# Cross-attention with a second four-token attention, output projection and residual

A Trainium2 kernel in Tile, and a series of changes to it. Each change is traced through the code, then its result is given.

The kernel works through 16 batches, and every second batch projects queries for a pair: TensorE forms `q_ps`, sync-queue DMAs move the pieces into `qT` by head, and `through_wk` folds in the key weights so that scores come straight from `enc`. A `setup` pool first holds weights from which `m` and `v2` are made for the four-token branch; it closes before `late`, `small` and `main` open and take over its bytes. Scores lie with keys on partitions, so the softmax maximum is taken across partitions by VectorE transposes, ScalarE applies the exponential, and a column of ones in `vs` gives the sums. PSUM is split into three two-bank slots (`ps2`) and two one-bank slots (`ps1`). Semaphores are generated from tile accesses, a tag's slots are handed out in code order, and NoSync edges hold the `after_one` and `after_two` matmuls behind the first score product.

## The reference

~~~python
import numpy as np
import jax
import jax.numpy as jnp
def _softmax(x, axis=-1):
    return jax.nn.softmax(x, axis=axis)
def _gelu(x):
    return jax.nn.gelu(x, approximate=True)
def _silu(x):
    return jax.nn.silu(x)
def _sigmoid(x):
    return jax.nn.sigmoid(x)
def _layernorm(x, axis=-1, eps=1e-05):
    m = jnp.mean(x, axis=axis, keepdims=True)
    v = jnp.var(x, axis=axis, keepdims=True)
    return (x - m) / jnp.sqrt(v + eps)
def _scatter_add(tgt, idx, src, axis=0):
    return tgt.at[idx].add(src)
def _segment_sum(src, seg, n):
    return jax.ops.segment_sum(src, seg, n)
kernel_name = 'mk_xattn_seq_d1_seqx_r2_59d396'
def setup_inputs(seed: int=0):
    np.random.seed(seed)
    _w = jnp.asarray
    def _rec_inputs():
        import jax
        import jax.numpy as jnp
        _rk = jax.random.key(seed)
        x = -0.0001548 + 1 * jax.random.normal(jax.random.fold_in(_rk, 1), (16, 100, 640), jnp.float32)
        _lenS = 100 - jax.random.randint(jax.random.fold_in(_rk, 7), (16,), 0, max(1, 100 // 4) + 1, jnp.int32)
        _lenS2 = 722 - jax.random.randint(jax.random.fold_in(_rk, 8), (16,), 0, max(1, 722 // 4) + 1, jnp.int32)
        _ctx_768P = jax.random.normal(jax.random.fold_in(_rk, 11), (16, 16, 384), jnp.float32)
        _ctx_768c = jax.random.dirichlet(jax.random.fold_in(_rk, 511), 0.3 * jnp.ones((16,), jnp.float32), (16, 722))
        _ctx_768t = jnp.einsum('bsk,bkd->bsd', _ctx_768c, _ctx_768P)
        _ctx_768t = _ctx_768t * jax.lax.rsqrt(jnp.mean(jnp.square(_ctx_768t)) + 1e-12) * 0.953939
        ctx_768 = 0.00141353 + 0.998943 * (_ctx_768t + 0.3 * jax.random.normal(jax.random.fold_in(_rk, 611), (16, 722, 384), jnp.float32))
        return (x, ctx_768)
    x, ctx_768 = _rec_inputs()
    def _L0_xattn_setup():
        import jax, jax.numpy as jnp
        import numpy as np
        HEADS = 8
        NUM_TOKENS = 4
        CROSS_ATTENTION_DIM = 384
        def _mha(q, k, v, heads=HEADS):
            B, Sq, H = q.shape
            Sk = k.shape[1]
            d = H // heads
            qh = q.reshape(B, Sq, heads, d).transpose(0, 2, 1, 3)
            kh = k.reshape(B, Sk, heads, d).transpose(0, 2, 1, 3)
            vh = v.reshape(B, Sk, heads, d).transpose(0, 2, 1, 3)
            scores = jnp.einsum('bhqd,bhkd->bhqk', qh, kh) * jnp.asarray(d, q.dtype) ** (-0.5)
            probs = jax.nn.softmax(scores, axis=-1)
            out = jnp.einsum('bhqk,bhkd->bhqd', probs, vh)
            return out.transpose(0, 2, 1, 3).reshape(B, Sq, H)
        key = jax.random.key(seed)
        ks = jax.random.split(key, 10)
        B, S, H, CAD, T = (4, 512, 640, CROSS_ATTENTION_DIM, NUM_TOKENS)
        sc = 0.02
        return {'hidden_states': jax.random.normal(ks[0], (B, S, H), jnp.float32), 'encoder_hidden_states': jax.random.normal(ks[1], (B, 77 + T, CAD), jnp.float32), 'Wq': jax.random.normal(ks[2], (H, H), jnp.float32) * sc, 'Wk': jax.random.normal(ks[3], (CAD, H), jnp.float32) * sc, 'Wv': jax.random.normal(ks[4], (CAD, H), jnp.float32) * sc, 'Wq_ca': jax.random.normal(ks[5], (T, H), jnp.float32) * sc, 'Wk_ca': jax.random.normal(ks[6], (CAD, H), jnp.float32) * sc, 'Wv_ca': jax.random.normal(ks[7], (CAD, H), jnp.float32) * sc, 'Wout': jax.random.normal(ks[8], (H, H), jnp.float32) * sc, 'b_out': jnp.zeros((H,), jnp.float32)}
    _L0_xattn_all = _L0_xattn_setup()
    _L0_xattn_in = {k: v for k, v in _L0_xattn_all.items() if k in ('Wq', 'Wk', 'Wv', 'Wq_ca', 'Wk_ca', 'Wv_ca', 'Wout', 'b_out')}
    del _L0_xattn_all
    return {'x': x, 'ctx_768': ctx_768, 'L0_xattn_Wq': _L0_xattn_in['Wq'], 'L0_xattn_Wk': _L0_xattn_in['Wk'], 'L0_xattn_Wv': _L0_xattn_in['Wv'], 'L0_xattn_Wq_ca': _L0_xattn_in['Wq_ca'], 'L0_xattn_Wk_ca': _L0_xattn_in['Wk_ca'], 'L0_xattn_Wv_ca': _L0_xattn_in['Wv_ca'], 'L0_xattn_Wout': _L0_xattn_in['Wout'], 'L0_xattn_b_out': _L0_xattn_in['b_out']}
def reference(x, ctx_768, L0_xattn_Wq, L0_xattn_Wk, L0_xattn_Wv, L0_xattn_Wq_ca, L0_xattn_Wk_ca, L0_xattn_Wv_ca, L0_xattn_Wout, L0_xattn_b_out):
    import jax
    import jax.numpy as jnp
    def _L0_xattn_ref(hidden_states, encoder_hidden_states, Wq, Wk, Wv, Wq_ca, Wk_ca, Wv_ca, Wout, b_out):
        import jax, jax.numpy as jnp
        import numpy as np
        HEADS = 8
        NUM_TOKENS = 4
        CROSS_ATTENTION_DIM = 384
        def _mha(q, k, v, heads=HEADS):
            B, Sq, H = q.shape
            Sk = k.shape[1]
            d = H // heads
            qh = q.reshape(B, Sq, heads, d).transpose(0, 2, 1, 3)
            kh = k.reshape(B, Sk, heads, d).transpose(0, 2, 1, 3)
            vh = v.reshape(B, Sk, heads, d).transpose(0, 2, 1, 3)
            scores = jnp.einsum('bhqd,bhkd->bhqk', qh, kh) * jnp.asarray(d, q.dtype) ** (-0.5)
            probs = jax.nn.softmax(scores, axis=-1)
            out = jnp.einsum('bhqk,bhkd->bhqd', probs, vh)
            return out.transpose(0, 2, 1, 3).reshape(B, Sq, H)
        residual = hidden_states
        unet_size = residual.shape[1]
        end_pos = encoder_hidden_states.shape[1] - NUM_TOKENS
        enc = encoder_hidden_states[:, :end_pos, :]
        ca = encoder_hidden_states[:, end_pos:, :]
        query = hidden_states @ Wq
        keyt = enc @ Wk
        valt = enc @ Wv
        hs = _mha(query, keyt, valt)
        ca_q1 = jnp.einsum('btc,th->bch', ca, Wq_ca)
        indices = np.linspace(0, CROSS_ATTENTION_DIM - 1, unet_size).astype(np.int64)
        ca_q1 = ca_q1[:, indices, :]
        ca_hs1 = _mha(ca_q1, residual, residual)
        ca_q2 = ca_hs1 @ Wq
        ca_k2 = ca @ Wk_ca
        ca_v2 = ca @ Wv_ca
        ca_hs2 = _mha(ca_q2, ca_k2, ca_v2)
        out = hs + ca_hs2
        out = out @ Wout + b_out
        out = out + residual
        return out
    x = _L0_xattn_ref(x, ctx_768, L0_xattn_Wq, L0_xattn_Wk, L0_xattn_Wv, L0_xattn_Wq_ca, L0_xattn_Wk_ca, L0_xattn_Wv_ca, L0_xattn_Wout, L0_xattn_b_out)
    return x
_drawn_inputs = setup_inputs
def setup_inputs(seed=0):
    import zlib
    import numpy as np
    out = dict(_drawn_inputs(seed))
    spreads = {'L0_xattn_b_out': (0.0, 0.1)}
    factors = {'L0_xattn_Wq': 8.0, 'L0_xattn_Wk': 8.0, 'L0_xattn_Wq_ca': 8.0, 'L0_xattn_Wk_ca': 8.0}
    for name, (base, spread) in spreads.items():
        noise = np.random.default_rng([zlib.crc32(name.encode()), seed]).standard_normal(out[name].shape)
        drawn = base * np.exp(spread * noise) if base else spread * noise
        out[name] = jnp.asarray(drawn.astype(out[name].dtype))
    for name, factor in factors.items():
        out[name] = (out[name] * factor).astype(out[name].dtype)
    return out
~~~

## The kernel

This version passes the check below.

~~~python
from contextlib import ExitStack
import concourse.bass as bass
import concourse.tile as tile
from concourse import mybir
from concourse.masks import make_identity
from concourse._compat import with_exitstack
F32 = mybir.dt.float32
AF = mybir.ActivationFunctionType
ALU = mybir.AluOpType
AX = mybir.AxisListType
PSUM = bass.MemoryType.PSUM
B, S, H = 16, 100, 640
NH, D = 8, 80
CAD, T = 384, 4
SK = 722 - T
P = 128
HC = H // P
CC = CAD // P
KC = [(k, min(P, SK - k)) for k in range(0, SK, P)]
ROWS = NH * S
NB = ROWS // 32
OC = [(r, min(P, B * S - r)) for r in range(0, B * S, P)]
HT = NH * T
SCALE = float(D) ** -0.5
LOW = -3.0e38
HEADS = [range(c * P // D, ((c + 1) * P - 1) // D + 1) for c in range(HC)]
NHC = max(len(r) for r in HEADS)
PIECES = []
for h in range(NH):
    lo = h * D
    while lo < (h + 1) * D:
        c = lo // P
        hi = min((h + 1) * D, (c + 1) * P)
        PIECES.append((h, c, lo - h * D, lo - c * P, hi - lo))
        lo = hi
@with_exitstack
def kernel_body(
    ctx: ExitStack,
    tc: tile.TileContext,
    x: bass.AP,
    xt: bass.AP,
    enct: bass.AP,
    cat: bass.AP,
    cas: bass.AP,
    wq: bass.AP,
    wqt: bass.AP,
    wkt: bass.AP,
    wv: bass.AP,
    wqcat: bass.AP,
    wkca: bass.AP,
    wvca: bass.AP,
    wout: bass.AP,
    bout: bass.AP,
    out: bass.AP,
):
    nc = tc.nc
    const = ctx.enter_context(tc.tile_pool(name="const", bufs=1))
    inp = ctx.enter_context(tc.tile_pool(name="inp", bufs=2))
    qpool = ctx.enter_context(tc.tile_pool(name="qpool", bufs=1))
    ps2 = ctx.enter_context(tc.tile_pool(name="ps2", bufs=3, space=PSUM))
    ps1 = ctx.enter_context(tc.tile_pool(name="ps1", bufs=2, space=PSUM))
    def psum2(name):
        return ps2.tile([P, 2, 512], F32, tag="ps2", name=name)
    def psum1(name):
        return ps1.tile([P, 512], F32, tag="ps1", name=name)
    def load_x(p):
        xT = inp.tile([P, 2, HC, S], F32, tag="xT", name=f"xT_{p}")
        nc.sync.dma_start(
            out=xT, in_=xt[2 * p : 2 * p + 2].rearrange("b p c s -> p b c s")
        )
        return xT
    def load_enc(b):
        enc = inp.tile([P, CC, SK], F32, tag="enc", name=f"enc_{b}")
        nc.sync.dma_start(out=enc, in_=enct[b])
        return enc
    wq_sb = const.tile([P, HC, H], F32, name="wq_sb")
    xT = load_x(0)
    for c in range(HC):
        nc.scalar.dma_start(out=wq_sb[:, c], in_=wq[c * P : (c + 1) * P])
    wkt_sb = const.tile([D, NH, CAD], F32, name="wkt_sb")
    wv_sb = const.tile([P, CC, H], F32, name="wv_sb")
    wout_sb = const.tile([P, HC, H], F32, name="wout_sb")
    bias = const.tile([P, H], F32, name="bias")
    wca = const.tile([P, HC, NH, T], F32, name="wca")
    nc.gpsimd.memset(wca, 0.0)
    ident = const.tile([P, P], F32, name="ident")
    make_identity(nc, ident)
    mask = const.tile([P, NH], F32, name="mask")
    nc.vector.tensor_reduce(
        mask, ident.rearrange("p (b h t) -> p h b t", b=4, h=NH), AX.XY, ALU.add
    )
    hmask = const.tile([P, HC, NHC], F32, name="hmask")
    nc.gpsimd.memset(hmask, 1.0)
    for c in range(HC):
        first = c * P - HEADS[c][0] * D
        nc.gpsimd.affine_select(
            out=hmask[:, c], in_=hmask[:, c], compare_op=ALU.is_ge, fill=0.0,
            base=first, pattern=[[-D, NHC]], channel_multiplier=1,
        )
        nc.gpsimd.affine_select(
            out=hmask[:, c], in_=hmask[:, c], compare_op=ALU.is_ge, fill=0.0,
            base=D - 1 - first, pattern=[[D, NHC]], channel_multiplier=-1,
        )
    p2pads = []
    for j in range(4):
        p2 = const.tile([S, P], F32, name=f"p2pad_{j}")
        nc.gpsimd.memset(p2, 0.0)
        p2pads.append(p2)
    m = const.tile([P, HC, B, HT], F32, name="m")
    v2 = const.tile([P, B // 4, H], F32, name="v2")
    e1 = const.tile([P, ROWS], F32, name="e1")
    nc.gpsimd.memset(e1[96:, :], LOW)
    ys = []
    for j in range(2):
        y = const.tile([S, NH, HT + 1], F32, name=f"y_{j}")
        nc.gpsimd.memset(y[:, :, HT:], 1.0)
        ys.append(y)
    moved = []
    after_one, after_two = [], []
    def project(p, xT):
        qT = qpool.tile([D, NH, 2, S], F32, tag="qT", name=f"qT_{p}")
        def product(q_ps, n, c):
            nc.tensor.matmul(
                q_ps.rearrange("p (j s) -> p j s", j=2),
                wq_sb[:, c, n * P : (n + 1) * P],
                xT[:, :, c, :],
                start=(c == 0),
                stop=(c == HC - 1),
            )
        def to_heads(q_ps, n):
            qc = qpool.tile([P, 2, S], F32, tag="qc", name=f"qc_{p}_{n}", bufs=2)
            nc.vector.tensor_copy(qc.rearrange("p j s -> p (j s)"), q_ps)
            for h, c, r, s, k in PIECES:
                if c == n:
                    moved.append(
                        nc.sync.dma_start(out=qT[r : r + k, h], in_=qc[s : s + k])
                    )
        if p == 0:
            two = [psum2(f"q_ps_{i}") for i in range(2)]
            q_pss = [t[:, i, : 2 * S] for t in two for i in range(2)]
            q_pss.append(psum1("q_ps_4")[:, : 2 * S])
            for c in range(HC):
                for n in range(HC):
                    product(q_pss[n], n, c)
            for n in range(HC):
                to_heads(q_pss[n], n)
        else:
            for n in range(HC):
                q_ps = psum1(f"q_ps_{p}_{n}")[:, : 2 * S]
                for c in range(HC):
                    product(q_ps, n, c)
                to_heads(q_ps, n)
        g_ps = psum1(f"g_ps_{p}")
        for c in range(HC):
            nc.tensor.matmul(
                g_ps[:HT, : 2 * S].rearrange("p (j s) -> p j s", j=2),
                wca[:, c].rearrange("p h t -> p (h t)"),
                xT[:, :, c, :],
                start=(c == 0),
                stop=(c == HC - 1),
            )
        g = qpool.tile([HT, 2, S], F32, tag="g", name=f"g_{p}", bufs=2)
        nc.scalar.copy(g.rearrange("p j s -> p (j s)"), g_ps[:HT, : 2 * S])
        return qT, g
    def through_wk(p, qT):
        qks = [
            qpool.tile([P, CC, ROWS], F32, tag="qk", name=f"qk_{2 * p + j}", bufs=3)
            for j in range(2)
        ]
        for c in range(CC):
            for g in range(2):
                k_ps = psum2(f"qk_ps_{p}_{c}_{g}")
                for i in range(4):
                    nc.tensor.matmul(
                        k_ps[:, i // 2, (i % 2) * 2 * S : (i % 2 + 1) * 2 * S],
                        wkt_sb[:, 4 * g + i, c * P : (c + 1) * P],
                        qT[:, 4 * g + i].rearrange("d j s -> d (j s)"),
                        start=True,
                        stop=True,
                    )
                k_v = k_ps[:, :, : 4 * S].rearrange("p u (v j s) -> p u v j s", v=2, j=2)
                for j in range(2):
                    nc.scalar.copy(
                        qks[j][:, c, 4 * g * S : 4 * (g + 1) * S].rearrange(
                            "p (u v s) -> p u v s", u=2, v=2
                        ),
                        k_v[:, :, :, j, :],
                    )
        return qks
    with tc.tile_pool(name="setup", bufs=1) as setup:
        wqt_sb = setup.tile([D, NH, H], F32, name="wqt_sb")
        wvca_sb = setup.tile([P, CC, H], F32, name="wvca_sb")
        cat_sb = setup.tile([P, CC, B * T], F32, name="cat_sb")
        va = setup.tile([B * T, H], F32, name="va")
        rowss = [
            setup.tile([B * T, 4, NH, T], F32, name=f"rows_{i}") for i in range(B // 4)
        ]
        k2T = setup.tile([D, NH, B * T], F32, name="k2T")
        wkca_sb = setup.tile([P, CC, H], F32, name="wkca_sb")
        nc.scalar.dma_start(out=cat_sb, in_=cat.rearrange("p c b t -> p c (b t)"))
        nc.scalar.dma_start(out=wkca_sb, in_=wkca.rearrange("(c p) n -> p c n", p=P))
        nc.scalar.dma_start(out=wkt_sb, in_=wkt.rearrange("(h d) c -> d h c", d=D))
        for h, c, r, s, k in PIECES:
            nc.gpsimd.dma_start(
                out=wca[s : s + k, c, h, :], in_=wqcat[h * D + r : h * D + r + k, :]
            )
        qT, g = project(0, xT)
        enc = load_enc(0)
        nc.scalar.dma_start(out=wqt_sb, in_=wqt.rearrange("(h d) r -> d h r", d=D))
        nc.scalar.dma_start(out=wvca_sb, in_=wvca.rearrange("(c p) n -> p c n", p=P))
        nc.scalar.dma_start(out=wv_sb, in_=wv.rearrange("(c p) n -> p c n", p=P))
        nc.gpsimd.dma_start(out=bias, in_=bout[0].partition_broadcast(P))
        nc.scalar.dma_start(out=wout_sb, in_=wout.rearrange("(c p) n -> p c n", p=P))
        k2_ps = psum1("k2_ps")
        for h in range(NH):
            for c in range(CC):
                nc.tensor.matmul(
                    k2_ps[:D, h * B * T : (h + 1) * B * T],
                    wkca_sb[:, c, h * D : (h + 1) * D],
                    cat_sb[:, c, :],
                    start=(c == 0),
                    stop=(c == CC - 1),
                )
        nc.vector.tensor_copy(k2T.rearrange("d h n -> d (h n)"), k2_ps[:D, :])
        for c in range(HC):
            m_ps = psum1(f"m_ps_{c}")
            for h in range(NH):
                after_one.append(nc.tensor.matmul(
                    m_ps[:, h * B * T : (h + 1) * B * T],
                    wqt_sb[:, h, c * P : (c + 1) * P],
                    k2T[:, h, :],
                    start=True,
                    stop=True,
                ))
            nc.vector.tensor_copy(
                m[:, c].rearrange("p b (h t) -> p h b t", h=NH),
                m_ps.rearrange("p (h b t) -> p h b t", h=NH, b=B),
            )
        qks = through_wk(0, qT)
        for n in range(2):
            va_ps = psum1(f"va_ps_{n}")
            for c in range(CC):
                after_two.append(nc.tensor.matmul(
                    va_ps[: B * T, : H // 2],
                    cat_sb[:, c, :],
                    wvca_sb[:, c, n * (H // 2) : (n + 1) * (H // 2)],
                    start=(c == 0),
                    stop=(c == CC - 1),
                ))
            nc.scalar.copy(
                va[:, n * (H // 2) : (n + 1) * (H // 2)], va_ps[: B * T, : H // 2]
            )
        for g4 in range(B // 4):
            rows = rowss[g4]
            nc.gpsimd.tensor_copy(
                rows,
                ident[: B * T, g4 * 4 * T : (g4 + 1) * 4 * T]
                .rearrange("p (b t) -> p b t", t=T)
                .unsqueeze(2)
                .to_broadcast([B * T, 4, NH, T]),
            )
            for n in range(2):
                v_ps = psum1(f"v2_ps_{g4}_{n}")
                after_two.append(nc.tensor.matmul(
                    v_ps[:, : 4 * D],
                    rows.rearrange("p b h t -> p (b h t)"),
                    va[:, n * 4 * D : (n + 1) * 4 * D],
                    start=True,
                    stop=True,
                ))
                nc.vector.tensor_tensor(
                    v2[:, g4, n * 4 * D : (n + 1) * 4 * D].rearrange(
                        "p (h d) -> p h d", d=D
                    ),
                    v_ps[:, : 4 * D].rearrange("p (h d) -> p h d", d=D),
                    mask[:, 4 * n : 4 * n + 4].unsqueeze(2).to_broadcast([P, 4, D]),
                    ALU.mult,
                )
    late = ctx.enter_context(tc.tile_pool(name="late", bufs=1, reuse_waits="tile"))
    small = ctx.enter_context(tc.tile_pool(name="small", bufs=2, reuse_waits="tile"))
    main = ctx.enter_context(tc.tile_pool(name="main", bufs=1, reuse_waits="tile"))
    def token_queries(b):
        ca = small.tile([HT, S], F32, tag="ca", name=f"ca_{b}")
        nc.sync.dma_start(
            out=ca, in_=cas[b].unsqueeze(0).to_broadcast([NH, T, S])
        )
        cad = main.tile([HT, NH, S], F32, tag="cad", name=f"cad_{b}")
        nc.gpsimd.tensor_tensor(
            cad,
            ca.unsqueeze(1).to_broadcast([HT, NH, S]),
            mask[:HT].unsqueeze(2).to_broadcast([HT, NH, S]),
            ALU.mult,
        )
        m2 = small.tile([P, HC, NHC, HT], F32, tag="m2", name=f"m2_{b}", bufs=1)
        nc.gpsimd.tensor_tensor(
            m2,
            m[:, :, b, :].unsqueeze(2).to_broadcast([P, HC, NHC, HT]),
            hmask.unsqueeze(3).to_broadcast([P, HC, NHC, HT]),
            ALU.mult,
        )
        return cad, m2
    vs = []
    for k, n in KC:
        v = late.tile([n, NH, D + 1], F32, name=f"v_{k}")
        nc.gpsimd.memset(v[:, :, D : D + 1], 1.0)
        vs.append(v)
    def wide(name):
        return main.tile([P, ROWS], F32, tag="wide", name=name, bufs=3)
    def over_partitions(top, name):
        turned = wide(f"turned_{name}").rearrange("p (b k) -> p b k", k=32)
        nc.vector.transpose(turned.rearrange("p b k -> p (b k)"), top)
        quad = small.tile([P, NB], F32, tag="quad", name=f"quad_{name}")
        nc.vector.tensor_reduce(quad, turned, AX.X, ALU.max)
        side = small.tile([32, 4, NB], F32, tag="side", name=f"side_{name}")
        for j in range(4):
            nc.vector.tensor_copy(side[:, j, :], quad[32 * j : 32 * j + 32, :])
        mx = small.tile([P, NB], F32, tag="mx", name=f"mx_{name}")
        for j in range(4):
            nc.vector.tensor_reduce(
                mx[32 * j : 32 * j + 32, :],
                side.rearrange("p q b -> p b q"),
                AX.X,
                ALU.max,
            )
        spread = wide(f"spread_{name}").rearrange("p (b k) -> p b k", k=32)
        nc.vector.tensor_copy(spread, mx.unsqueeze(2).to_broadcast([P, NB, 32]))
        over = wide(f"over_{name}")
        nc.vector.transpose(over, spread.rearrange("p b k -> p (b k)"))
        return over
    class Second:
        def __init__(self, b, xT, g, cad, m2):
            self.b, self.xT, self.g, self.cad, self.m2 = b, xT[:, b % 2], g[:, b % 2], cad, m2
        def softmax1(self):
            b = self.b
            s_ps = psum2(f"s1_ps_{b}")
            for n in range(2):
                nc.tensor.matmul(
                    s_ps[:S, n, : 4 * S],
                    self.g,
                    self.cad[:, 4 * n : 4 * n + 4, :].rearrange("p h s -> p (h s)"),
                    start=True,
                    stop=True,
                )
            nc.scalar.copy(
                e1[:S].rearrange("p (n r) -> p n r", n=2), s_ps[:S, :, : 4 * S]
            )
            over = over_partitions(e1, f"1_{b}")
            nc.vector.tensor_tensor(e1[:S], e1[:S], over[:S], ALU.subtract)
            nc.scalar.activation(e1[:S], e1[:S], AF.Exp, scale=SCALE)
        def values1(self):
            b = self.b
            y_ps = psum1(f"y_ps_{b}")
            for c in range(HC):
                lo, n = HEADS[c][0], len(HEADS[c])
                nc.tensor.matmul(
                    y_ps[:S, lo * HT : (lo + n) * HT],
                    self.xT[:, c, :],
                    self.m2[:, c, :n, :].rearrange("p h k -> p (h k)"),
                    start=(c == 0),
                    stop=(c == HC - 1),
                    skip_group_check=True,
                )
            self.y = ys[b % 2]
            nc.vector.tensor_copy(
                self.y[:, :, :HT],
                y_ps[:S, : NH * HT].rearrange("p (h k) -> p h k", h=NH),
            )
        def softmax2(self):
            b = self.b
            z_ps = psum1(f"z_ps_{b}")
            for h in range(NH):
                nc.tensor.matmul(
                    z_ps[:S, h * (HT + 1) : (h + 1) * (HT + 1)],
                    e1[:S, h * S : (h + 1) * S],
                    self.y[:, h, :],
                    start=True,
                    stop=True,
                )
            z_v = z_ps[:S, : NH * (HT + 1)].rearrange("p (h k) -> p h k", h=NH)
            rz = small.tile([S, NH], F32, tag="rz", name=f"rz_{b}")
            nc.vector.reciprocal(rz.unsqueeze(2), z_v[:, :, HT:])
            z = small.tile([S, NH, HT], F32, tag="z", name=f"z_{b}")
            nc.vector.tensor_tensor(
                z, z_v[:, :, :HT], rz.unsqueeze(2).to_broadcast([S, NH, HT]), ALU.mult
            )
            s2 = small.tile([S, NH, T], F32, tag="s2", name=f"s2_{b}")
            nc.vector.tensor_reduce(
                s2.rearrange("p h t -> p (h t)"),
                z.rearrange("p h k -> p k h"),
                AX.X,
                ALU.add,
            )
            mx = small.tile([S, NH], F32, tag="mx2", name=f"mx2_{b}")
            nc.vector.tensor_reduce(mx, s2, AX.X, ALU.max)
            e = small.tile([S, NH, T], F32, tag="e2", name=f"e2_{b}")
            nc.vector.tensor_tensor(
                e, s2, mx.unsqueeze(2).to_broadcast([S, NH, T]), ALU.subtract
            )
            nc.scalar.activation(e, e, AF.Exp, scale=SCALE)
            sm = small.tile([S, NH], F32, tag="sm2", name=f"sm2_{b}")
            nc.vector.tensor_reduce(sm, e, AX.X, ALU.add)
            nc.vector.reciprocal(sm, sm)
            j = b % 4
            nc.vector.tensor_tensor(
                p2pads[j][:, j * HT : (j + 1) * HT].rearrange("p (h t) -> p h t", t=T),
                e,
                sm.unsqueeze(2).to_broadcast([S, NH, T]),
                ALU.mult,
            )
        def transpose2(self):
            b = self.b
            t_ps = psum1(f"p2t_ps_{b}")
            nc.tensor.transpose(t_ps[:, :S], p2pads[b % 4], ident[:S, :S])
            self.p2T = small.tile([P, S], F32, tag="p2T", name=f"p2T_{b}")
            nc.vector.tensor_copy(self.p2T, t_ps[:, :S])
    hsTs = {}
    def hsT_of(r):
        if r not in hsTs:
            hsTs[r] = late.tile([P, HC, P], F32, tag="hsT", name=f"hsT_{r}", bufs=2)
        return hsTs[r]
    class Last:
        def __init__(self, b, hs, p2T):
            self.b, self.hs, self.p2T = b, hs, p2T
        def transpose(self):
            b, hs = self.b, self.hs
            c_ps = psum2(f"c_ps_{b}")
            for n in range(2):
                nc.tensor.matmul(
                    c_ps[:S, n, : H // 2],
                    self.p2T,
                    v2[:, b // 4, n * (H // 2) : (n + 1) * (H // 2)],
                    start=True,
                    stop=True,
                )
            hs_v = hs.rearrange("p (n f) -> p n f", n=2)
            nc.vector.tensor_tensor(hs_v, c_ps[:S, :, : H // 2], hs_v, ALU.add)
            t_ps = psum1(f"hst_ps_{b}")
            for c in range(HC):
                nc.tensor.transpose(
                    t_ps[:, c * S : (c + 1) * S],
                    hs[:, c * P : (c + 1) * P],
                    ident[:S, :S],
                )
            t_v = t_ps[:, : HC * S].rearrange("p (c s) -> p c s", c=HC)
            lo = b * S
            while lo < (b + 1) * S:
                r = lo // P
                hi = min((b + 1) * S, (r + 1) * P)
                nc.vector.tensor_copy(
                    hsT_of(r)[:, :, lo - r * P : hi - r * P],
                    t_v[:, :, lo - b * S : hi - b * S],
                )
                lo = hi
        def project(self):
            b = self.b
            for r, (lo, n) in enumerate(OC):
                if not b * S < lo + n <= (b + 1) * S:
                    continue
                xn = late.tile([n, H], F32, tag="xn", name=f"xn_{r}", bufs=2)
                nc.sync.dma_start(
                    out=xn, in_=x.rearrange("b s n -> (b s) n")[lo : lo + n]
                )
                nc.gpsimd.tensor_tensor(xn, xn, bias[:n], ALU.add)
                o_ps = psum2(f"o_ps_{r}")
                for c in range(HC):
                    for k in range(2):
                        nc.tensor.matmul(
                            o_ps[:n, k, : H // 2],
                            hsT_of(r)[:, c, :n],
                            wout_sb[:, c, k * (H // 2) : (k + 1) * (H // 2)],
                            start=(c == 0),
                            stop=(c == HC - 1),
                        )
                xv = xn.rearrange("p (n f) -> p n f", n=2)
                nc.vector.tensor_tensor(xv, o_ps[:n, :, : H // 2], xv, ALU.add)
                nc.gpsimd.dma_start(
                    out=out.rearrange("b s n -> (b s) n")[lo : lo + n], in_=xn
                )
    last = None
    tokens = token_queries(0)
    for b in range(B):
        p = b // 2
        second = Second(b, xT, g, *tokens)
        qk, e_in = qks[b % 2], enc
        with tc.issue_after(moved[-1].ins):
            if b % 2 == 0 and b + 2 < B:
                xT_next = load_x(p + 1)
            if b + 1 < B:
                enc = load_enc(b + 1)
        if b + 1 < B:
            tokens = token_queries(b + 1)
        between = [
            [second.softmax1],
            [second.values1],
            [last.transpose] if last else [],
            [last.project] if last else [],
            [],
            [second.softmax2],
        ]
        st = []
        top = wide(f"top_{b}")
        for i, (k, n) in enumerate(KC):
            s_ps = psum2(f"s_ps_{b}_{i}")
            for c in range(CC):
                for n2 in range(2):
                    product = nc.tensor.matmul(
                        s_ps[:n, n2, : 4 * S],
                        e_in[:, c, k : k + n],
                        qk[:, c, n2 * 4 * S : (n2 + 1) * 4 * S],
                        start=(c == 0),
                        stop=(c == CC - 1),
                    )
            if b == 0 and i == 0:
                for held in after_one + after_two:
                    tc.add_manual_dep(
                        held.ins,
                        product.ins.name,
                        mybir.DependencyInfo(
                            mybir.DependencyClass.NoSync, mybir.DependencyReason.DATA
                        ),
                        reason="setup",
                    )
            e = main.tile([n, ROWS], F32, tag="st", name=f"st_{b}_{i}", bufs=len(KC) + 1)
            nc.scalar.copy(
                e.rearrange("p (g r) -> p g r", g=2), s_ps[:n, :, : 4 * S]
            )
            st.append(e)
            if i == 1:
                nc.vector.tensor_tensor(top, st[0], st[1], ALU.max)
            elif i > 1:
                nc.vector.tensor_tensor(top[:n], top[:n], e, ALU.max)
            for stage in between[i]:
                stage()
        over = over_partitions(top, f"{b}")
        if b % 2 == 0 and b + 2 < B:
            qT, g_next = project(p + 1, xT_next)
        elif b + 1 < B:
            xT, g, qks = xT_next, g_next, through_wk(p + 1, qT)
        for i, (k, n) in enumerate(KC):
            v_ps = psum2(f"v_ps_{b}_{i}")
            for c in range(CC):
                for n2 in range(2):
                    nc.tensor.matmul(
                        v_ps[:n, n2, : 4 * D],
                        e_in[:, c, k : k + n],
                        wv_sb[:, c, n2 * 4 * D : (n2 + 1) * 4 * D],
                        start=(c == 0),
                        stop=(c == CC - 1),
                    )
            src = v_ps[:n, :, : 4 * D].rearrange("p g (h d) -> p g h d", d=D)
            dst = vs[i][:, :, :D].rearrange("p (g h) d -> p g h d", g=2)
            if i % 2:
                nc.vector.tensor_copy(dst, src)
            else:
                nc.scalar.copy(dst, src)
            nc.vector.tensor_tensor(st[i], st[i], over[:n], ALU.subtract)
            nc.scalar.activation(st[i], st[i], AF.Exp, scale=SCALE)
        second.transpose2()
        a_ps = psum2(f"a_ps_{b}")
        for h in range(NH):
            for i in range(len(KC)):
                nc.tensor.matmul(
                    a_ps[:S, h // 4, (h % 4) * (D + 1) : (h % 4 + 1) * (D + 1)],
                    st[i][:, h * S : (h + 1) * S],
                    vs[i][:, h, :],
                    start=(i == 0),
                    stop=(i == len(KC) - 1),
                )
        a_v = a_ps[:S, :, : 4 * (D + 1)].rearrange("p g (h e) -> p g h e", e=D + 1)
        rs = small.tile([S, 2, 4], F32, tag="rs", name=f"rs_{b}")
        nc.vector.reciprocal(rs.unsqueeze(3), a_v[:, :, :, D : D + 1])
        hs = late.tile([S, H], F32, tag="hs", name=f"hs_{b}")
        nc.vector.tensor_tensor(
            hs.rearrange("p (g h d) -> p g h d", g=2, h=4),
            a_v[:, :, :, :D],
            rs.unsqueeze(3).to_broadcast([S, 2, 4, D]),
            ALU.mult,
        )
        last = Last(b, hs, second.p2T)
    last.transpose()
    last.project()
def kernel(
    x,
    ctx_768,
    L0_xattn_Wq,
    L0_xattn_Wk,
    L0_xattn_Wv,
    L0_xattn_Wq_ca,
    L0_xattn_Wk_ca,
    L0_xattn_Wv_ca,
    L0_xattn_Wout,
    L0_xattn_b_out,
):
    import numpy as np
    import concourse.bacc as bacc
    from concourse.bass_utils import run_bass_kernel_spmd
    x, ctx = np.asarray(x), np.asarray(ctx_768)
    enc, ca = ctx[:, :SK], ctx[:, SK:]
    picked = np.linspace(0, CAD - 1, S).astype(np.int64)
    arrays = {
        "x": x,
        "xt": x.reshape(B, S, HC, P).transpose(0, 3, 2, 1),
        "enct": enc.reshape(B, SK, CC, P).transpose(0, 3, 2, 1),
        "cat": ca.reshape(B, T, CC, P).transpose(3, 2, 0, 1),
        "cas": ca[:, :, picked],
        "wq": np.asarray(L0_xattn_Wq),
        "wqt": np.asarray(L0_xattn_Wq).T,
        "wkt": np.asarray(L0_xattn_Wk).T,
        "wv": np.asarray(L0_xattn_Wv),
        "wqcat": np.asarray(L0_xattn_Wq_ca).T,
        "wkca": np.asarray(L0_xattn_Wk_ca),
        "wvca": np.asarray(L0_xattn_Wv_ca),
        "wout": np.asarray(L0_xattn_Wout),
        "bout": np.asarray(L0_xattn_b_out).reshape(1, H),
    }
    arrays = {f"in_{n}": np.ascontiguousarray(a) for n, a in arrays.items()}
    nc = bacc.Bacc("TRN2", target_bir_lowering=False, num_devices=1)
    args = [
        nc.dram_tensor(n, a.shape, mybir.dt.from_np(a.dtype), kind="ExternalInput").ap()
        for n, a in arrays.items()
    ]
    args.append(nc.dram_tensor("out_0", (B, S, H), F32, kind="ExternalOutput").ap())
    with tile.TileContext(nc) as tc:
        kernel_body(tc, *args)
    r = run_bass_kernel_spmd(nc, [arrays], core_ids=[0])
    return r.results[0]["out_0"]
~~~

## The check

Each version is built for the chip and then run in the instruction-level simulator with its race detector on. The run must end, and the outputs must be finite and agree with the reference within bounds. A version can fail by a data race (a PSUM bank conflict among them), a semaphore race, a deadlock, NaN or inf, wrong values, a read of memory that it has not written, or a refusal by the build. The simulator fills memory that was never written with NaN and refuses most reads of bytes that still belong to an earlier tile. Tile gives a tile its slot at its first write; tiles of one tag take their slots in the order in which the code first writes them, while other ready work may be reordered; a deadlock over slots is found when the kernel is built.

## Change 1, to the kernel above

~~~diff
--- before.py
+++ after.py
@@ -207,8 +207,8 @@
         qT, g = project(0, xT)
         enc = load_enc(0)
         nc.scalar.dma_start(out=wqt_sb, in_=wqt.rearrange("(h d) r -> d h r", d=D))
+        nc.scalar.dma_start(out=wv_sb, in_=wv.rearrange("(c p) n -> p c n", p=P))
         nc.scalar.dma_start(out=wvca_sb, in_=wvca.rearrange("(c p) n -> p c n", p=P))
-        nc.scalar.dma_start(out=wv_sb, in_=wv.rearrange("(c p) n -> p c n", p=P))
         nc.gpsimd.dma_start(out=bias, in_=bout[0].partition_broadcast(P))
         nc.scalar.dma_start(out=wout_sb, in_=wout.rearrange("(c p) n -> p c n", p=P))
         k2_ps = psum1("k2_ps")
@@ -510,8 +510,8 @@
                         start=(c == 0),
                         stop=(c == CC - 1),
                     )
-            if b == 0 and i == 0:
-                for held in after_one + after_two:
+            if b == 0 and i in (0, 2):
+                for held in after_two if i else after_one:
                     tc.add_manual_dep(
                         held.ins,
                         product.ins.name,
~~~

The change swaps the `wv_sb` and `wvca_sb` loads on the scalar queue and ties the `after_two` matmuls to the third score product of `b == 0` instead of the first, leaving `after_one` at the first. Two things are to be checked: whether `s_ps_0_2` can get its slot without writing bytes that `after_two` still needs, and whether `y_ps_0` can follow the `v2_ps` tiles in tag `ps1`.

`ps2` hands out its three slots in code order: at `b == 0` that is `s_ps_0_0`, `s1_ps_0` (from `between[0]`), `s_ps_0_1`, `s_ps_0_2`. `s1_ps_0` multiplies by `cad_0`, which GpSimd computes from `ca_0`, a DMA target in `small`. `late` needs 28,352 bytes per partition (15,552 for `vs`, 5,120 each for `hsT` and `xn`, 2,560 for `hs`), so `small` starts at 28,352 with tag `ca`. In the closed `setup`, `wqt_sb` and `wvca_sb` fill 28,160 bytes and `cat_sb` the next 768. Both `ca` slots therefore touch `cat_sb`.

The circle closes here. `ca_0` waits for the six `va_ps` matmuls, which read `cat_sb`. They are in `after_two`, held behind the last product of `s_ps_0_2`. `s_ps_0_2` must follow `s1_ps_0` in its tag, `s1_ps_0` needs `cad_0`, and `cad_0` needs `ca_0`.

In `ps1`, `y_ps_0` comes after eight `v2_ps` tiles, all held as well. It is stuck with them, but `s_ps_0_2` neither reads it nor shares its tag, so it adds no second circle.

Verdict: it deadlocks.

Result: the version deadlocked.

~~~text
DeadlockException: Deadlock detected!
  line 623, in kernel: with tile.TileContext(nc) as tc:
~~~

## Change 2, to the kernel above

~~~diff
--- before.py
+++ after.py
@@ -116,7 +116,6 @@
         nc.gpsimd.memset(y[:, :, HT:], 1.0)
         ys.append(y)
     moved = []
-    after_one, after_two = [], []
     def project(p, xT):
         qT = qpool.tile([D, NH, 2, S], F32, tag="qT", name=f"qT_{p}")
         def product(q_ps, n, c):
@@ -190,16 +189,16 @@
     with tc.tile_pool(name="setup", bufs=1) as setup:
         wqt_sb = setup.tile([D, NH, H], F32, name="wqt_sb")
         wvca_sb = setup.tile([P, CC, H], F32, name="wvca_sb")
-        cat_sb = setup.tile([P, CC, B * T], F32, name="cat_sb")
         va = setup.tile([B * T, H], F32, name="va")
         rowss = [
             setup.tile([B * T, 4, NH, T], F32, name=f"rows_{i}") for i in range(B // 4)
         ]
         k2T = setup.tile([D, NH, B * T], F32, name="k2T")
+        cat_sb = setup.tile([P, CC, B * T], F32, name="cat_sb")
         wkca_sb = setup.tile([P, CC, H], F32, name="wkca_sb")
+        nc.scalar.dma_start(out=wkt_sb, in_=wkt.rearrange("(h d) c -> d h c", d=D))
         nc.scalar.dma_start(out=cat_sb, in_=cat.rearrange("p c b t -> p c (b t)"))
         nc.scalar.dma_start(out=wkca_sb, in_=wkca.rearrange("(c p) n -> p c n", p=P))
-        nc.scalar.dma_start(out=wkt_sb, in_=wkt.rearrange("(h d) c -> d h c", d=D))
         for h, c, r, s, k in PIECES:
             nc.gpsimd.dma_start(
                 out=wca[s : s + k, c, h, :], in_=wqcat[h * D + r : h * D + r + k, :]
@@ -207,8 +206,8 @@
         qT, g = project(0, xT)
         enc = load_enc(0)
         nc.scalar.dma_start(out=wqt_sb, in_=wqt.rearrange("(h d) r -> d h r", d=D))
+        nc.scalar.dma_start(out=wv_sb, in_=wv.rearrange("(c p) n -> p c n", p=P))
         nc.scalar.dma_start(out=wvca_sb, in_=wvca.rearrange("(c p) n -> p c n", p=P))
-        nc.scalar.dma_start(out=wv_sb, in_=wv.rearrange("(c p) n -> p c n", p=P))
         nc.gpsimd.dma_start(out=bias, in_=bout[0].partition_broadcast(P))
         nc.scalar.dma_start(out=wout_sb, in_=wout.rearrange("(c p) n -> p c n", p=P))
         k2_ps = psum1("k2_ps")
@@ -225,31 +224,31 @@
         for c in range(HC):
             m_ps = psum1(f"m_ps_{c}")
             for h in range(NH):
-                after_one.append(nc.tensor.matmul(
+                nc.tensor.matmul(
                     m_ps[:, h * B * T : (h + 1) * B * T],
                     wqt_sb[:, h, c * P : (c + 1) * P],
                     k2T[:, h, :],
                     start=True,
                     stop=True,
-                ))
+                )
             nc.vector.tensor_copy(
                 m[:, c].rearrange("p b (h t) -> p h b t", h=NH),
                 m_ps.rearrange("p (h b t) -> p h b t", h=NH, b=B),
             )
         qks = through_wk(0, qT)
-        for n in range(2):
-            va_ps = psum1(f"va_ps_{n}")
-            for c in range(CC):
-                after_two.append(nc.tensor.matmul(
-                    va_ps[: B * T, : H // 2],
+        va_ps = psum2("va_ps")
+        for c in range(CC):
+            for n in range(2):
+                nc.tensor.matmul(
+                    va_ps[: B * T, n, : H // 2],
                     cat_sb[:, c, :],
                     wvca_sb[:, c, n * (H // 2) : (n + 1) * (H // 2)],
                     start=(c == 0),
                     stop=(c == CC - 1),
-                ))
-            nc.scalar.copy(
-                va[:, n * (H // 2) : (n + 1) * (H // 2)], va_ps[: B * T, : H // 2]
-            )
+                )
+        nc.scalar.copy(
+            va.rearrange("p (n f) -> p n f", n=2), va_ps[: B * T, :, : H // 2]
+        )
         for g4 in range(B // 4):
             rows = rowss[g4]
             nc.gpsimd.tensor_copy(
@@ -259,20 +258,20 @@
                 .unsqueeze(2)
                 .to_broadcast([B * T, 4, NH, T]),
             )
+            v_ps = psum2(f"v2_ps_{g4}")
             for n in range(2):
-                v_ps = psum1(f"v2_ps_{g4}_{n}")
-                after_two.append(nc.tensor.matmul(
-                    v_ps[:, : 4 * D],
+                nc.tensor.matmul(
+                    v_ps[:, n, : 4 * D],
                     rows.rearrange("p b h t -> p (b h t)"),
                     va[:, n * 4 * D : (n + 1) * 4 * D],
                     start=True,
                     stop=True,
-                ))
+                )
                 nc.vector.tensor_tensor(
                     v2[:, g4, n * 4 * D : (n + 1) * 4 * D].rearrange(
                         "p (h d) -> p h d", d=D
                     ),
-                    v_ps[:, : 4 * D].rearrange("p (h d) -> p h d", d=D),
+                    v_ps[:, n, : 4 * D].rearrange("p (h d) -> p h d", d=D),
                     mask[:, 4 * n : 4 * n + 4].unsqueeze(2).to_broadcast([P, 4, D]),
                     ALU.mult,
                 )
@@ -416,7 +415,7 @@
     hsTs = {}
     def hsT_of(r):
         if r not in hsTs:
-            hsTs[r] = late.tile([P, HC, P], F32, tag="hsT", name=f"hsT_{r}", bufs=2)
+            hsTs[r] = main.tile([P, HC, P], F32, tag="hsT", name=f"hsT_{r}", bufs=2)
         return hsTs[r]
     class Last:
         def __init__(self, b, hs, p2T):
@@ -456,7 +455,7 @@
             for r, (lo, n) in enumerate(OC):
                 if not b * S < lo + n <= (b + 1) * S:
                     continue
-                xn = late.tile([n, H], F32, tag="xn", name=f"xn_{r}", bufs=2)
+                xn = main.tile([n, H], F32, tag="xn", name=f"xn_{r}", bufs=2)
                 nc.sync.dma_start(
                     out=xn, in_=x.rearrange("b s n -> (b s) n")[lo : lo + n]
                 )
@@ -503,22 +502,12 @@
             s_ps = psum2(f"s_ps_{b}_{i}")
             for c in range(CC):
                 for n2 in range(2):
-                    product = nc.tensor.matmul(
+                    nc.tensor.matmul(
                         s_ps[:n, n2, : 4 * S],
                         e_in[:, c, k : k + n],
                         qk[:, c, n2 * 4 * S : (n2 + 1) * 4 * S],
                         start=(c == 0),
                         stop=(c == CC - 1),
-                    )
-            if b == 0 and i == 0:
-                for held in after_one + after_two:
-                    tc.add_manual_dep(
-                        held.ins,
-                        product.ins.name,
-                        mybir.DependencyInfo(
-                            mybir.DependencyClass.NoSync, mybir.DependencyReason.DATA
-                        ),
-                        reason="setup",
                     )
             e = main.tile([n, ROWS], F32, tag="st", name=f"st_{b}_{i}", bufs=len(KC) + 1)
             nc.scalar.copy(
~~~

The change removes the manual dependencies, reorders setup tiles and scalar-queue loads, moves `va_ps` and `v_ps` to `psum2`, and allocates `hsT` and `xn` from `main`. Two things are to be checked: whether the two interleaved accumulation groups of `va_ps` keep their partial sums apart, and whether `late`, `small` and `main` tiles on the bytes of `setup` are written only after its last readers.

`va_ps` is a `[P, 2, 512]` F32 tile, so index `n` selects a whole 2 KiB bank. The six matmuls alternate between `n` = 0 and `n` = 1, each group with `start` at `c == 0`. By the Trainium skill's page "PSUM — Partial Sum Buffer", a starting matmul clears the written-bits of its own bank only. The start in bank 1 leaves bank 0's bits set, so `c` = 1 and 2 add in both. The scalar copy depends on both groups. Each `v_ps` half is a single product in its own bank.

The readers of `setup` are 24 `k2_ps` matmuls, 40 `m_ps` matmuls, 6 `va_ps` matmuls and 8 into `v_ps`. A tile's release depends on all its accessors, and later tiles on those bytes wait for it.

Those readers need only `setup`, `const` and PSUM data. In `ps2` the order is two `q_ps`, six `qk_ps`, `va_ps`, four `v2_ps`, then `s_ps_0_0`, and those before `s_ps_0_0` are emptied into `qc`, `qk`, `va` and `v2`, never into the new pools. With the manual edges gone, no reader waits for a later score, and every wait resolves. Moving `hsT` and `xn` leaves the pools' sum at 71,296 bytes.

Verdict: it passes the check.

Result: the version passed the check.

## Change 3, on top of change 2

~~~diff
--- before.py
+++ after.py
@@ -115,7 +115,6 @@
         y = const.tile([S, NH, HT + 1], F32, name=f"y_{j}")
         nc.gpsimd.memset(y[:, :, HT:], 1.0)
         ys.append(y)
-    moved = []
     def project(p, xT):
         qT = qpool.tile([D, NH, 2, S], F32, tag="qT", name=f"qT_{p}")
         def product(q_ps, n, c):
@@ -131,9 +130,7 @@
             nc.vector.tensor_copy(qc.rearrange("p j s -> p (j s)"), q_ps)
             for h, c, r, s, k in PIECES:
                 if c == n:
-                    moved.append(
-                        nc.sync.dma_start(out=qT[r : r + k, h], in_=qc[s : s + k])
-                    )
+                    nc.sync.dma_start(out=qT[r : r + k, h], in_=qc[s : s + k])
         if p == 0:
             two = [psum2(f"q_ps_{i}") for i in range(2)]
             q_pss = [t[:, i, : 2 * S] for t in two for i in range(2)]
@@ -187,15 +184,10 @@
                     )
         return qks
     with tc.tile_pool(name="setup", bufs=1) as setup:
+        cat_sb = setup.tile([P, CC, B * T], F32, name="cat_sb")
+        wkca_sb = setup.tile([P, CC, H], F32, name="wkca_sb")
         wqt_sb = setup.tile([D, NH, H], F32, name="wqt_sb")
         wvca_sb = setup.tile([P, CC, H], F32, name="wvca_sb")
-        va = setup.tile([B * T, H], F32, name="va")
-        rowss = [
-            setup.tile([B * T, 4, NH, T], F32, name=f"rows_{i}") for i in range(B // 4)
-        ]
-        k2T = setup.tile([D, NH, B * T], F32, name="k2T")
-        cat_sb = setup.tile([P, CC, B * T], F32, name="cat_sb")
-        wkca_sb = setup.tile([P, CC, H], F32, name="wkca_sb")
         nc.scalar.dma_start(out=wkt_sb, in_=wkt.rearrange("(h d) c -> d h c", d=D))
         nc.scalar.dma_start(out=cat_sb, in_=cat.rearrange("p c b t -> p c (b t)"))
         nc.scalar.dma_start(out=wkca_sb, in_=wkca.rearrange("(c p) n -> p c n", p=P))
@@ -220,6 +212,7 @@
                     start=(c == 0),
                     stop=(c == CC - 1),
                 )
+        k2T = setup.tile([D, NH, B * T], F32, name="k2T")
         nc.vector.tensor_copy(k2T.rearrange("d h n -> d (h n)"), k2_ps[:D, :])
         for c in range(HC):
             m_ps = psum1(f"m_ps_{c}")
@@ -246,38 +239,19 @@
                     start=(c == 0),
                     stop=(c == CC - 1),
                 )
+        va = setup.tile([B * T, H], F32, name="va")
         nc.scalar.copy(
             va.rearrange("p (n f) -> p n f", n=2), va_ps[: B * T, :, : H // 2]
         )
-        for g4 in range(B // 4):
-            rows = rowss[g4]
-            nc.gpsimd.tensor_copy(
-                rows,
-                ident[: B * T, g4 * 4 * T : (g4 + 1) * 4 * T]
-                .rearrange("p (b t) -> p b t", t=T)
-                .unsqueeze(2)
-                .to_broadcast([B * T, 4, NH, T]),
-            )
-            v_ps = psum2(f"v2_ps_{g4}")
-            for n in range(2):
-                nc.tensor.matmul(
-                    v_ps[:, n, : 4 * D],
-                    rows.rearrange("p b h t -> p (b h t)"),
-                    va[:, n * 4 * D : (n + 1) * 4 * D],
-                    start=True,
-                    stop=True,
-                )
-                nc.vector.tensor_tensor(
-                    v2[:, g4, n * 4 * D : (n + 1) * 4 * D].rearrange(
-                        "p (h d) -> p h d", d=D
-                    ),
-                    v_ps[:, n, : 4 * D].rearrange("p (h d) -> p h d", d=D),
-                    mask[:, 4 * n : 4 * n + 4].unsqueeze(2).to_broadcast([P, 4, D]),
-                    ALU.mult,
-                )
-    late = ctx.enter_context(tc.tile_pool(name="late", bufs=1, reuse_waits="tile"))
-    small = ctx.enter_context(tc.tile_pool(name="small", bufs=2, reuse_waits="tile"))
-    main = ctx.enter_context(tc.tile_pool(name="main", bufs=1, reuse_waits="tile"))
+        for b in range(B):
+            for h in range(NH):
+                r = (b % 4) * HT + h * T
+                nc.sync.dma_start(
+                    out=v2[r : r + T, b // 4, h * D : (h + 1) * D],
+                    in_=va[b * T : (b + 1) * T, h * D : (h + 1) * D],
+                )
+    main = ctx.enter_context(tc.tile_pool(name="main", bufs=1))
+    small = ctx.enter_context(tc.tile_pool(name="small", bufs=2))
     def token_queries(b):
         ca = small.tile([HT, S], F32, tag="ca", name=f"ca_{b}")
         nc.sync.dma_start(
@@ -300,7 +274,7 @@
         return cad, m2
     vs = []
     for k, n in KC:
-        v = late.tile([n, NH, D + 1], F32, name=f"v_{k}")
+        v = main.tile([n, NH, D + 1], F32, name=f"v_{k}")
         nc.gpsimd.memset(v[:, :, D : D + 1], 1.0)
         vs.append(v)
     def wide(name):
@@ -481,12 +455,10 @@
         p = b // 2
         second = Second(b, xT, g, *tokens)
         qk, e_in = qks[b % 2], enc
-        with tc.issue_after(moved[-1].ins):
-            if b % 2 == 0 and b + 2 < B:
-                xT_next = load_x(p + 1)
-            if b + 1 < B:
-                enc = load_enc(b + 1)
+        if b % 2 == 0 and b + 2 < B:
+            xT_next = load_x(p + 1)
         if b + 1 < B:
+            enc = load_enc(b + 1)
             tokens = token_queries(b + 1)
         between = [
             [second.softmax1],
@@ -558,7 +530,7 @@
         a_v = a_ps[:S, :, : 4 * (D + 1)].rearrange("p g (h e) -> p g h e", e=D + 1)
         rs = small.tile([S, 2, 4], F32, tag="rs", name=f"rs_{b}")
         nc.vector.reciprocal(rs.unsqueeze(3), a_v[:, :, :, D : D + 1])
-        hs = late.tile([S, H], F32, tag="hs", name=f"hs_{b}")
+        hs = main.tile([S, H], F32, tag="hs", name=f"hs_{b}")
         nc.vector.tensor_tensor(
             hs.rearrange("p (g h d) -> p g h d", g=2, h=4),
             a_v[:, :, :, :D],
~~~

The change fills `v2` by DMA from `va` in per-batch, per-head blocks instead of masked matmuls, drops `issue_after` and `reuse_waits`, and merges `late` into `main`. Two things are to be checked: whether every element of `v2` that the `c_ps` matmuls read has been written, and whether `main` and `small` tiles on the bytes of `va` wait for the DMAs that read it.

`v2` is `[P, B // 4, H]` in `const`, and no memset touches it. The new loop issues 16 × 8 = 128 DMAs, each writing four partitions from `r` and the 80 columns `h * D : (h + 1) * D`. Each partition of a group therefore receives 80 of its 640 columns, one eighth of the tile. In the version it starts from, the multiplication by `mask` wrote every column and put zeros outside the block.

`Last.transpose` multiplies `self.p2T` by `v2[:, b // 4, n * (H // 2) : (n + 1) * (H // 2)]`, all 128 partitions and 320 columns. For `c_ps_0` with `n` = 0, partition 0 holds columns 0 to 79, and 80 to 319 were never written. The read meets unwritten memory. On a chip it matters too: the rows of the current batch carry nonzero weights, so stale contents of other heads' columns would be added.

The 128 DMAs are recorded as readers of `va`, and the release of `va` depends on all its accessors. Tiles of `main` and `small` on those bytes wait for them, so that place holds.

Verdict: it reads memory that it has not written, or goes out of bounds.

Result: the version read memory that it had not written, or went out of bounds.

~~~text
RuntimeError: Attempt to read data for sbuf tensor v2_112 (id: 21) accessed memory that's partially uninitialized
~~~
